# A change to a kernel

A Trainium2 kernel in raw Bass for eight cores. Each change is traced through the code before it is run; then its result is given, and at the end why.

## The inputs

From the reference program:

~~~python
kernel_name = 'mk_prb_d1_jaxref_1024_2764e6'
~~~

The reference program's inputs, by name, type and shape, before any split over the cores:

~~~text
L0_attn_x: float32 [8, 4096, 1024]
L0_attn_W_in: float32 [4192, 1024]
L0_attn_W_dt: float32 [2048, 64]
L0_attn_b_dt: float32 [2048]
L0_attn_A_log: float32 [2048, 16]
L0_attn_D: float32 [2048]
L0_attn_conv_w: float32 [2048, 1, 4]
L0_attn_conv_b: float32 [2048]
L0_attn_W_out: float32 [1024, 2048]
L0_attn_ln_g: float32 [1024]
L0_attn_ln_b: float32 [1024]
L0_ffn_CB: float32 [1024, 1024]
L0_ffn_SCB: float32 [1024]
L0_ffn_bias: float32 [1024]
~~~

## The kernel

This version passes the check below. Parts that the changes do not touch are left out, as marked.

~~~python
import math
import numpy as np
from contextlib import ExitStack
import concourse.bass as bass
import concourse.mybir as mybir
from concourse.bass_utils import run_bass_kernel_spmd
F32 = mybir.dt.float32
F32R = mybir.dt.float32r
BF16 = mybir.dt.bfloat16
AF = mybir.ActivationFunctionType
ALU = mybir.AluOpType
L, D, DI, NS, RK = 4096, 1024, 2048, 16, 64
NJ = DI // 128
NK = D // 128
T = 1024
NW = L // T
NTB = T // 128
NSTEP = NW * NJ
NG = NSTEP * NS
NB = NG // 4
EPS = 1e-5
def build_nc():
# ... lines 23 to 28 left out
    Wx = din("Wx", [NJ, 128, NK * 128])
    Wz = din("Wz", [NJ, 128, NK * 128])
    Wpre_in = din("Wpre_in", [128, NK * 96])
    Wdt_in = din("Wdt_in", [RK, DI])
    WoU = din("WoU", [6, 128, 8 * 512])
# ... lines 34 to 39 left out
    lnrow = din("lnrow", [4, D])
    out = nc.dram_tensor("out", [L, D], F32, kind="ExternalOutput").ap()
    h_WoU = dscr("h_WoU", [6, 128, 8 * 512], BF16)
    h_xnT = dscr("h_xnT", [128, NK, L], BF16)
    h_C = dscr("h_C", [NW, NS, T], BF16)
    h_yg = dscr("h_yg", [128, NJ, L], BF16)
    stk = ExitStack()
    ent = stk.enter_context
    with stk:
        def sem(name):
            return ent(nc.semaphore(name))
        def sb(name, shape, dtype):
# ... lines 52 to 71 stand in the diff
        qO = [sem("qOa"), sem("qOb"), sem("qOc")]
        qWT = sem("qWT")
        A_neg = sb("A_neg", [128, NJ * NS], F32)
# ... lines 75 to 81 stand in the diff
        identb = sb("identb", [128, 128], BF16)
        cns = sb("cns", [128, 4], F32)
        lng = sb("lng", [128, D], F32)
        lnb = sb("lnb", [128, D], F32)
# ... lines 86 to 97 stand in the diff
        st1 = sb("st1", [128, NW * NTB, 4], F32)
        dtp = [sb("dtp_a", [RK, T], BF16), sb("dtp_b", [RK, T], BF16)]
        Cev = sb("Cev", [80, 128], BF16)
        Btn = [sb("Btn_a", [128, NTB, NS], BF16), sb("Btn_b", [128, NTB, NS], BF16)]
        BD = sb("BD", [128, NS, NTB, 128], BF16)
        xs = sb("xs", [128, T + 4], F32R)
# ... lines 104 to 120 stand in the diff
        rr = sb("rr", [128, D], F32)
        ff = sb("ff", [128, D], F32)
        st2 = sb("st2", [128, 8], F32)
        pXt = [ent(nc.psum_tensor("pX_a", [128, T], F32)), ent(nc.psum_tensor("pX_b", [128, T], F32))]
        pYt = ent(nc.psum_tensor("pY_t", [128, T], F32))
        pM = ent(nc.psum_tensor("pM_t", [128, T], F32))
        M0, M1 = pM[:, 0:512], pM[:, 512:1024]
# ... lines 128 to 133 left out
        def o_step(s):
            return s - NJ if NJ <= s < NSTEP else None
        def ln2_step(s):
            q = o_step(s - 1)
            return q // 2 if q is not None and q % 2 == 1 else None
        NOQ = (NW - 1) * NJ
# ... lines 140 to 149 stand in the diff
            else:
                eng.wait_ge(qX1[2], 16 * (i - NTB + 1))
        def T_wait(eng, i):
            if i < NTB:
                eng.wait_ge(qT[i % 2], 16 * (i // 2 + 1))
            else:
                eng.wait_ge(qT[0], 16 * (NTB // 2 + i - NTB + 1))
# ... lines 157 to 162 left out
        def x2_wait(eng, i):
            if i < NOT:
                eng.wait_ge(qX2[0], 16 * (i + 1))
            else:
                k = i - NOT
                eng.wait_ge(qX2[k % 2], 16 * ((NOT if k % 2 == 0 else 0) + k // 2 + 1))
# ... lines 169 to 177 left out
        def _(sync):
            sync.dma_start(out=identf[:], in_=ident).then_inc(qC, 16)
            sync.dma_start(out=A_neg[:], in_=A_logr).then_inc(qC, 16)
            sync.dma_start(out=convw[:], in_=convw_c).then_inc(qC, 16)
            sync.dma_start(out=convb[:], in_=convb_c).then_inc(qC, 16)
            sync.dma_start(out=bdt[:], in_=bdt_c).then_inc(qC, 16)
# ... lines 184 to 191 stand in the diff
                if i + 2 < NTB:
                    sync.dma_start(out=xin_of(i)[:], in_=x[tok(i + 2), :]).then_inc(qX1[i % 2], 16)
                T_wait(sync, i)
# ... lines 195 to 211 stand in the diff
                else:
                    sync.wait_ge(qWS, 16 * 6)
                src = h_WoU[u % 6].rearrange("p (k o) -> p k o", o=512)
                sync.dma_start(out=wo[u % 2][:], in_=src).then_inc(qWO[u % 2], 16)
            for s in range(-1, NSTEP):
# ... lines 217 to 225 stand in the diff
                    if i > NTB:
                        sync.wait_ge(pLN, i)
                        sync.wait_ge(qXS[1], 16 * (i - NTB))
# ... lines 229 to 252 stand in the diff
                q = o_step(s)
                if q is not None:
                    wo_load(3 * q + 2)
# ... lines 256 to 261 stand in the diff
            sync.wait_ge(pX, NG)
            for u in range(4):
                sync.dma_start(out=wo_tail(u), in_=h_WoU[u].rearrange("p (k o) -> p k o", o=512)).then_inc(qWT, 16)
            for k in range(NTB):
                i = NOT + k
                sync.wait_ge(vO, k + 1)
                sync.dma_start(out=out[tok(i), :], in_=out_tail[k % 2][:]).then_inc(qO[k % 2], 16)
            sync.wait_ge(qO[2], 16 * NOT)
# ... lines 270 to 272 left out
        def _(tensor):
            tensor.wait_ge(qCW, 32)
            tensor.wait_ge(vC, 1)
            def ln_small(i):
                src = xnT[:, :, tok(i)] if i < NTB else xnTt[:]
# ... lines 278 to 289 left out
            def do_X(g):
# ... lines 291 to 294 left out
                if s % NJ == 0:
                    if w == 0:
                        tensor.wait_ge(vBD, n + 1)
                    else:
                        tensor.wait_ge(gBD, (w - 1) * NS + n + 1)
                if g >= 2:
                    tensor.wait_ge(vS, g - 1)
                for tb in range(NTB):
                    ins = tensor.matmul(pXt[g % 2][:, tok(tb)], dtuT[s % 2][:, tb, :], BD[:, n, tb, :], start=True, stop=True)
                ins.then_inc(pX, 1)
            def do_y(b):
                s, q = divmod(b, 4)
# ... lines 307 to 316 stand in the diff
                        hs = slice(h * 512, (h + 1) * 512)
                        ins = tensor.matmul(pYt[:, hs], identb[:], hb[b % 2][:, k, hs], start=False, stop=(q == 3 and k == 3))
                ins.then_inc(pY, 1)
            for s in range(-1, NSTEP):
                w, j = divmod(s, NJ)
                p = s + 1
                pw, pj = divmod(p, NJ)
                q = o_step(s)
                more = p < NSTEP
# ... lines 326 to 336 stand in the diff
                                tensor.wait_ge(aOY, o_step(s - 1) + 1)
                            elif s >= 0:
# ... lines 339 to 347 stand in the diff
                        tensor.wait_ge(gK, p + 1)
                        tensor.wait_ge(aXS, p + 1)
                        for h in range(2):
                            for k in range(4):
                                ins = tensor.matmul((M0, M1)[h], kdiag[:, k, :], xs[:, h * 512 + k:h * 512 + k + 512], start=(k == 0), stop=(k == 3))
                        ins.then_inc(pCV, 1)
                    if more and n == 6:
                        tensor.wait_ge(aU, p + 1)
                        if pj == 0:
                            tensor.wait_ge(aSM, NTB * (pw + 1))
                        for h in range(2):
                            ins = tensor.matmul((M0, M1)[h], Wdt[:, tok(pj)], dtp[pw % 2][:, h * 512:(h + 1) * 512], start=True, stop=True)
# ... lines 360 to 393 stand in the diff
            tensor.wait_ge(aOY, NOQ)
            tensor.wait_ge(aOF, NOQ)
            tensor.wait_ge(vS, NG)
            for k in range(NTB):
                i = NOT + k
                po, pf = pO_tail[k % 2]
# ... lines 400 to 402 left out
                for h in range(2):
                    hs = slice(h * 512, (h + 1) * 512)
                    for jj in range(NJ):
                        ins = tensor.matmul(po[:, hs], ygt_tail[k % 2][:, jj, :], wo_tail(3 * h + jj // 8)[:, jj % 8, :], start=(jj == 0), stop=(jj == 15))
                ins.then_inc(pT, 1)
                if k >= 2:
                    tensor.wait_ge(vT2, k - 1)
                for h in range(2):
                    hs = slice(h * 512, (h + 1) * 512)
                    for kk in range(NK):
                        ins = tensor.matmul(pf[:, hs], xnT[:, kk, tok(k)], wo_tail(3 * h + 2)[:, kk, :], start=(kk == 0), stop=(kk == 7))
# ... lines 414 to 423 stand in the diff
            def rstd(dst, src, mid, eps, done, k):
                scalar.activation(out=mid, in_=src, func=AF.Ln, scale=cns[:, 0:1], bias=eps).then_inc(done, 1)
                scalar.wait_ge(done, 2 * k + 1)
                scalar.activation(out=dst, in_=mid, func=AF.Exp, scale=-0.5).then_inc(done, 1)
            def rstd1(i):
                scalar.activation(out=st[:, 4:5], in_=st[:, 3:4], func=AF.Ln, scale=cns[:, 0:1], bias=cns[:, 1:2]).then_inc(aRS, 1)
                scalar.wait_ge(aRS, 2 * i + 1)
# ... lines 431 to 433 left out
            def ln_small(i):
# ... lines 435 to 437 left out
                scalar.copy(out=dtp[wb][:, tok(i % NTB)], in_=ps[0:RK, 0:128])
                if i >= 1:
                    scalar.wait_ge(qCS, 16 * i)
                scalar.copy(out=Cev[64:80, :], in_=ps[64:80, 0:128])
                scalar.copy(out=Btn[wb][:, i % NTB, :], in_=ps[:, 128:144]).then_inc(aSM, 1)
            for i in range(NTB):
# ... lines 444 to 450 stand in the diff
                    ln_small(i - 1)
# ... lines 452 to 457 stand in the diff
                pw, pj = divmod(p, NJ)
                more = p < NSTEP
                qp = o_step(s - 1)
                t1 = ln1_step(s)
                ts = lnsmall_step(s)
                t2 = ln2_step(s)
                for n in range(NS):
# ... lines 465 to 539 stand in the diff
                scalar.wait_ge(vR, k + 1)
                stats(out_tail[k % 2][:], st2, nst).then_inc(aS2, 1)
                nst += 1
                scalar.wait_ge(vT2, k + 1)
                rstd(st2[:, 5:6], st2[:, 3:4], st2[:, 4:5], cns[:, 1:2], aR2, NOT + k)
        @block.vector
        def _(vector):
            vector.memset(cns[:, 0:1], 1.0 / D)
            vector.memset(cns[:, 1:2], EPS)
# ... lines 549 to 560 stand in the diff
            vector.tensor_scalar(out=A_neg[:], in0=A_neg[:], scalar1=-1.0, scalar2=None, op0=ALU.mult).then_inc(vC, 1)
            tiny = 0
            for i in range(NTB):
                vector.wait_ge(aST, i + 1)
                vector.tensor_scalar(out=st[:, 2:3], in0=st[:, 0:1], scalar1=-1.0 / D, scalar2=None, op0=ALU.mult).then_inc(vK, 1)
                tiny += 1
# ... lines 567 to 579 left out
            def scan(g):
                s, n = divmod(g, NS)
                w, j = divmod(s, NJ)
                b = g // 4
                vector.wait_ge(pX, g + 1)
                vector.wait_ge(aE, g + 1)
                if n % 4 == 0:
                    if b >= 2:
                        vector.wait_ge(pY, b - 1)
# ... lines 589 to 595 stand in the diff
                w, j = divmod(s, NJ)
                vector.wait_ge(vS, 4 * b + 4)
                if w + 1 < NW:
# ... lines 599 to 613 stand in the diff
                po, pf = pO_tail[k % 2]
                xr, rt = xres_tail[k % 2], out_tail[k % 2]
                if k >= 2:
                    vector.wait_ge(qO[k % 2], 16 * (k // 2))
                elif k == 0:
                    vector.wait_ge(qO[2], 16 * NOT)
# ... lines 620 to 643 left out
                vector.scalar_tensor_tensor(out=rt[:], in0=rt[:], scalar=st2[:, 5:6], in1=ff[:],
                                            op0=ALU.mult, op1=ALU.add).then_inc(vK, 1)
                small += 1
                vector.wait_ge(vK, small)
                vector.wait_ge(gXB, k + 1)
                vector.tensor_tensor(out=rt[:], in0=rt[:], in1=xr[:], op=ALU.add).then_inc(vO, 1)
        @block.gpsimd
        def _(gpsimd):
# ... lines 652 to 672 stand in the diff
                p = s + 1
# ... lines 674 to 752 stand in the diff
                    gpsimd.dma_start(out=out[tok(t2), :], in_=rr[:]).then_inc(qO[2], 16)
                if t1 is not None:
                    gpsimd.wait_ge(aRS, 2 * t1 + 2)
                    gpsimd.wait_ge(gTI, t1 - NTB + 1)
                    T_wait(gpsimd, t1 - 1)
                    gpsimd.tensor_copy(out=st1[:, t1, 1:2], in_=st[:, 2:3])
                    gpsimd.tensor_scalar(out=xn[:], in0=xin[:], scalar1=st[:, 2:3], scalar2=st1[:, t1, 0:1],
                                         op0=ALU.add, op1=ALU.mult).then_inc(gXN, 1)
                if q is not None and q % 2 == 0:
                    i = q // 2
                    if i >= 1:
                        gpsimd.wait_ge(gO, i)
                    gpsimd.dma_start(out=xres[:], in_=x[tok(i), :]).then_inc(qX2[0], 16)
                nx = ln1_step(s + 1)
                if nx is not None:
# ... lines 768 to 782 stand in the diff
                i = NOT + k
                if k >= 2:
                    gpsimd.wait_ge(pT, 2 * k - 3)
                gpsimd.dma_start(out=ygt_tail[k % 2], in_=h_yg[:, :, tok(i)]).then_inc(qYT[k % 2], 16)
                if k == 0:
                    gpsimd.wait_ge(gO, NOT)
# ... lines 789 to 809 left out
        hs = slice(h * 512, (h + 1) * 512)
# ... lines 811 to 842 left out
~~~

## The check

Each version is built for the chip and then run in the instruction-level simulator with its race detector on. The run must end, and the outputs must be finite and agree with the reference within bounds. A version can fail by a data race, a semaphore race, a deadlock, NaN or inf, wrong values, a read of memory that it has not written, or a refusal by the build. The simulator fills memory that was never written with NaN and refuses most reads of bytes that still belong to an earlier tile.

## Change 1, to the kernel above

~~~diff
--- before.py
+++ after.py
@@ -52,20 +52,19 @@
             return ent(nc.sbuf_tensor(name, shape, dtype))
         pX, pY, pXS, pCV, pDT, pLN, pZ, pOU, pT = [sem(n) for n in (
             "pX", "pY", "pXS", "pCV", "pDT", "pLN", "pZ", "pOU", "pT")]
-        aC, aE, aXS, aU, aDT, aZ, aYS, aOY, aOF, aST, aRS, aSM, aS2, aR2, aSQ, aV = [sem(n) for n in (
-            "aC", "aE", "aXS", "aU", "aDT", "aZ", "aYS", "aOY", "aOF", "aST", "aRS", "aSM", "aS2", "aR2", "aSQ", "aV")]
+        aC, aE, aXS, aU, aDT, aZ, aYS, aOY, aOF, aST, aRS, aSM, aS2, aR2, aSQ, aV, aFR = [sem(n) for n in (
+            "aC", "aE", "aXS", "aU", "aDT", "aZ", "aYS", "aOY", "aOF", "aST", "aRS", "aSM", "aS2", "aR2", "aSQ", "aV", "aFR")]
         vC, vS, vK, vH, vTI, vXN, vBD, vR, vT2, vO = [sem(n) for n in (
             "vC", "vS", "vK", "vH", "vTI", "vXN", "vBD", "vR", "vT2", "vO")]
-        gK, gHU, gDT, gDTU, gYG, gBD, gTI, gXN, gR, gT2, gO, gSEQ, gXB = [sem(n) for n in (
-            "gK", "gHU", "gDT", "gDTU", "gYG", "gBD", "gTI", "gXN", "gR", "gT2", "gO", "gSEQ", "gXB")]
-        qC, qCW, qWS, qXW, qCS, qXL = [sem(n) for n in ("qC", "qCW", "qWS", "qXW", "qCS", "qXL")]
+        gK, gHU, gDT, gDTU, gYG, gBD, gTI, gXN, gR, gT2, gO, gSEQ, gXB, gFF, gLN, gDD = [sem(n) for n in (
+            "gK", "gHU", "gDT", "gDTU", "gYG", "gBD", "gTI", "gXN", "gR", "gT2", "gO", "gSEQ", "gXB", "gFF", "gLN", "gDD")]
+        qC, qCW, qWS, qXW, qCS, qXL, qLN, qWx, qWz, qYS = [sem(n) for n in (
+            "qC", "qCW", "qWS", "qXW", "qCS", "qXL", "qLN", "qWx", "qWz", "qYS")]
         qX1 = [sem("qX1a"), sem("qX1b"), sem("qX1c")]
         qT = [sem("qTa"), sem("qTb")]
         qXS = [sem("qXSa"), sem("qXSb")]
-        qW = [sem("qWa"), sem("qWb")]
-        qCB = [sem("qCBa"), sem("qCBb")]
+        qCB = [sem("qCBa"), sem("qCBb"), sem("qCBc"), sem("qCBd")]
         qDT = [sem("qDTa"), sem("qDTb")]
-        qYS = [sem("qYSa"), sem("qYSb")]
         qWO = [sem("qWOa"), sem("qWOb")]
         qYT = [sem("qYTa"), sem("qYTb")]
         qX2 = [sem("qX2a"), sem("qX2b")]
@@ -75,7 +74,6 @@
         convw = sb("convw", [128, NJ * 4], F32)
         convb = sb("convb", [128, NJ], F32)
         bdt = sb("bdt", [128, NJ], F32)
-        bdt60 = sb("bdt60", [128, NJ], F32)
         Dcol = sb("Dcol", [128, NJ], F32)
         Dhl = sb("Dhl", [128, NJ, 2], BF16)
         identf = sb("identf", [128, 128], F32)
@@ -86,12 +84,11 @@
         scb = sb("scb", [128, D], F32)
         Wpre = sb("Wpre", [128, NK, 96], BF16)
         Wdt = sb("Wdt", [RK, DI], BF16)
-        wx = [sb("wx_a", [128, NK, 128], BF16), sb("wx_b", [128, NK, 128], BF16)]
-        wz = [sb("wz_a", [128, NK, 128], BF16), sb("wz_b", [128, NK, 128], BF16)]
+        wx = sb("wx", [128, NK, 128], BF16)
+        wz = sb("wz", [128, NK, 128], BF16)
         wo = [sb("wo_a", [128, 8, 512], BF16), sb("wo_b", [128, 8, 512], BF16)]
         xin = sb("xin", [128, D], F32)
         xn = sb("xn", [128, D], BF16)
-        junk = sb("junk", [128, D], BF16)
         xnT = sb("xnT", [128, NK, T], BF16)
         xnTt = sb("xnTt", [128, NK, 128], BF16)
         st = sb("st", [128, 8], F32)
@@ -104,17 +101,16 @@
         hist = sb("hist", [128, NJ, 4], F32R)
         kdiag = sb("kdiag", [128, 4, 128], F32R)
         ddiag = [sb("ddiag_a", [128, 2, 128], BF16), sb("ddiag_b", [128, 2, 128], BF16)]
-        ut = [sb("ut_a", [128, T], BF16), sb("ut_b", [128, T], BF16)]
+        ut = sb("ut", [128, T], BF16)
         dt = [sb("dt_a", [128, T], BF16), sb("dt_b", [128, T], BF16)]
         dtu = sb("dtu", [128, T], BF16)
         dtuT = [sb("dtuT_a", [128, NTB, 128], BF16), sb("dtuT_b", [128, NTB, 128], BF16)]
         sz = [sb("sz_a", [128, T], BF16), sb("sz_b", [128, T], BF16)]
-        dA = [sb("dA_" + c, [128, T], F32) for c in "abcd"]
+        dA = [sb("dA_" + c, [128, T], F32) for c in "abc"]
         hb = [sb("hb_a", [128, 4, T], BF16), sb("hb_b", [128, 4, T], BF16)]
         carry = sb("carry", [128, NJ * NS], BF16)
-        Cbc = [sb("Cbc_a", [128, 4, T], BF16), sb("Cbc_b", [128, 4, T], BF16)]
+        Cbc = sb("Cbc", [128, NS, T], BF16)
         ysb = sb("ysb", [128, T], F32)
-        yg = [sb("yg_a", [128, T], BF16), sb("yg_b", [128, T], BF16)]
         ygt = sb("ygt", [128, NJ, 128], BF16)
         xnt = sb("xnt", [128, NK, 128], BF16)
         xres = sb("xres", [128, D], F32)
@@ -140,10 +136,12 @@
         NOT = NOQ // 2
         def tok(i):
             return slice(i * 128, (i + 1) * 128)
+        def h_C_of(i):
+            return h_C[i // NTB][:, tok(i % NTB)]
         def xin_of(i):
             return (xin, xres)[i % 2] if i < NTB else xin
         def xn_of(i):
-            return (xn, yg[0])[i % 2] if i < NTB else xn
+            return (xn, sz[0])[i % 2] if i < NTB else xn
         def x1_wait(eng, i):
             if i < NTB:
                 eng.wait_ge(qX1[i % 2], 16 * (i // 2 + 1))
@@ -184,8 +182,6 @@
             sync.dma_start(out=Dcol[:], in_=D_c).then_inc(qC, 16)
             for i in range(2):
                 sync.dma_start(out=xin_of(i)[:], in_=x[tok(i), :]).then_inc(qX1[i % 2], 16)
-            for r, dst in enumerate((lng, lnb, scb, ff)):
-                sync.dma_start(out=dst[:], in_=lnrow[r:r + 1, :].to_broadcast([128, D])).then_inc(qC, 16)
             for i in range(NTB):
                 sync.wait_ge(vXN, i + 1)
                 sync.dma_start_transpose(out=xnT[:, :, tok(i)], in_=xn_of(i)[:]).then_inc(qT[i % 2], 16)
@@ -195,17 +191,16 @@
                 sync.dma_start(out=h_xnT[:, :, tok(i)], in_=xnT[:, :, tok(i)]).then_inc(qXS[0], 16)
                 if i >= 1:
                     sync.wait_ge(aSM, i)
-                    sync.dma_start(out=h_C[(i - 1) // NTB][:, tok((i - 1) % NTB)], in_=Cev[64:80, :]).then_inc(qCS, 16)
+                    sync.dma_start(out=h_C_of(i - 1), in_=Cev[64:80, :]).then_inc(qCS, 16)
             sync.wait_ge(aSM, NTB)
-            sync.dma_start(out=h_C[0][:, tok(NTB - 1)], in_=Cev[64:80, :]).then_inc(qCS, 16)
-            def cbc_load(b):
-                w, q = b // (4 * NJ), b % 4
-                if b % (4 * NJ) == 0:
+            sync.dma_start(out=h_C_of(NTB - 1), in_=Cev[64:80, :]).then_inc(qCS, 16)
+            def cbc_load(w, q):
+                if q == 0:
                     sync.wait_ge(qCS, 16 * NTB * (w + 1))
-                if b >= 2:
-                    sync.wait_ge(vH, b - 1)
+                if w >= 1:
+                    sync.wait_ge(vH, 4 * (NJ * w - 1) + q + 1)
                 src = h_C[w][4 * q:4 * q + 4, :].unsqueeze(0).to_broadcast([128, 4, T])
-                sync.dma_start(out=Cbc[b % 2][:], in_=src).then_inc(qCB[b % 2], 16)
+                sync.dma_start(out=Cbc[:, 4 * q:4 * q + 4, :], in_=src).then_inc(qCB[q], 16)
             def wo_load(u):
                 if u >= 2:
                     sync.wait_ge(pOU, u - 1)
@@ -217,9 +212,10 @@
                 w, j = divmod(s, NJ)
                 p = s + 1
                 if s == -1:
-                    cbc_load(0)
-                if s >= 0:
-                    cbc_load(4 * s + 1)
+                    for q in range(4):
+                        cbc_load(0, q)
+                if s >= 1 and j == 0:
+                    cbc_load(w, 3)
                 i = ln1_step(s - 1)
                 if i is not None:
                     sync.wait_ge(gXN, i - NTB + 1)
@@ -229,24 +225,17 @@
                     sync.dma_start_transpose(out=xnTt[:], in_=xn[:]).then_inc(qT[0], 16)
                     T_wait(sync, i)
                     sync.dma_start(out=h_xnT[:, :, tok(i)], in_=xnTt[:]).then_inc(qXS[1], 16)
-                if s >= 0:
-                    cbc_load(4 * s + 2)
+                if j == NJ - 1 and 0 <= s and w + 1 < NW:
+                    cbc_load(w + 1, 0)
+                    cbc_load(w + 1, 1)
+                if i is not None:
+                    sync.wait_ge(aSM, i + 1)
+                    sync.dma_start(out=h_C_of(i), in_=Cev[64:80, :]).then_inc(qCS, 16)
                 if p < NSTEP:
                     sync.wait_ge(gDTU, p + 1)
                     if p >= 2:
                         sync.wait_ge(pX, 16 * (p - 1))
                     sync.dma_start_transpose(out=dtuT[p % 2][:], in_=dtu[:]).then_inc(qDT[p % 2], 16)
-                if s >= 0:
-                    cbc_load(4 * s + 3)
-                if i is not None:
-                    sync.wait_ge(aSM, i + 1)
-                    sync.dma_start(out=h_C[i // NTB][:, tok(i % NTB)], in_=Cev[64:80, :]).then_inc(qCS, 16)
-                if j == NJ - 2 and 0 <= s and w + 1 < NW:
-                    sync.wait_ge(pZ, p + 1)
-                    sync.wait_ge(qXS[1], 16 * NTB * (w + 1))
-                    sync.dma_start(out=xnT[:], in_=h_xnT[:, :, (w + 1) * T:(w + 2) * T]).then_inc(qXW, 16)
-                if 0 <= s and 4 * s + 4 < NB:
-                    cbc_load(4 * s + 4)
                 if s == NJ - 1:
                     wo_load(0)
                     wo_load(1)
@@ -256,6 +245,12 @@
                     if q + 1 < NOQ:
                         wo_load(3 * q + 3)
                         wo_load(3 * q + 4)
+                if j == NJ - 1 and 0 <= s and w + 1 < NW:
+                    cbc_load(w + 1, 2)
+                if j == NJ - 2 and 0 <= s and w + 1 < NW:
+                    sync.wait_ge(pZ, p + 1)
+                    sync.wait_ge(qXS[1], 16 * NTB * (w + 1))
+                    sync.dma_start(out=xnT[:], in_=h_xnT[:, :, (w + 1) * T:(w + 2) * T]).then_inc(qXW, 16)
             for u in (4, 5):
                 sync.wait_ge(pOU, 3 * NOQ)
                 sync.dma_start(out=wo_tail(u), in_=h_WoU[u].rearrange("p (k o) -> p k o", o=512)).then_inc(qWT, 16)
@@ -307,10 +302,11 @@
                 if q == 0:
                     if s >= 1:
                         tensor.wait_ge(aYS, s)
+                    tensor.wait_ge(gDD, s + 1)
                     for h in range(2):
                         hs = slice(h * 512, (h + 1) * 512)
                         for r in range(2):
-                            tensor.matmul(pYt[:, hs], ddiag[s % 2][:, r, :], ut[s % 2][:, hs], start=(r == 0), stop=False)
+                            tensor.matmul(pYt[:, hs], ddiag[s % 2][:, r, :], ut[:, hs], start=(r == 0), stop=False)
                 tensor.wait_ge(vH, b + 1)
                 for k in range(4):
                     for h in range(2):
@@ -326,11 +322,9 @@
                 for n in range(NS):
                     if 0 <= 16 * s + n + 1 < NG:
                         do_X(16 * s + n + 1)
-                    if s >= 0 and n % 4 == 1 and 4 * s + n // 4 >= 1:
-                        do_y(4 * s + n // 4 - 1)
                     if more and n in (0, 1, 2):
                         if n == 0:
-                            tensor.wait_ge(qW[p % 2], 32 * (p // 2 + 1))
+                            tensor.wait_ge(qWx, 16 * (p + 1))
                             if pw >= 1 and pj == 0:
                                 tensor.wait_ge(qXW, 16 * pw)
                             if o_step(s - 1) is not None:
@@ -339,9 +333,9 @@
                                 tensor.wait_ge(aZ, p)
                         if n == 1 and o_step(s - 1) is not None:
                             tensor.wait_ge(aOF, o_step(s - 1) + 1)
+                        h = 0 if n == 0 else 1
                         for k in range(*((0, 8), (0, 4), (4, 8))[n]):
-                            h = 0 if n == 0 else 1
-                            ins = tensor.matmul((M0, M1)[h], wx[p % 2][:, k, :], xnT[:, k, h * 512:(h + 1) * 512], start=(k == 0), stop=(k == NK - 1))
+                            ins = tensor.matmul((M0, M1)[h], wx[:, k, :], xnT[:, k, h * 512:(h + 1) * 512], start=(k == 0), stop=(k == NK - 1))
                         if n == 2:
                             ins.then_inc(pXS, 1)
                     if more and n == 4:
@@ -360,34 +354,38 @@
                         ins.then_inc(pDT, 1)
                     i = lnsmall_step(s)
                     if n == 7 and i is not None:
-                        tensor.wait_ge(aDT, p + 1)
+                        if more:
+                            tensor.wait_ge(aFR, p + 1)
                         ln_small(i)
                     if more and n in (8, 9, 10):
                         if n == 8:
-                            tensor.wait_ge(aDT, p + 1)
+                            tensor.wait_ge(qWz, 16 * (p + 1))
+                            tensor.wait_ge(aFR, p + 1)
                             if i is not None:
                                 tensor.wait_ge(aSM, i + 1)
                         h = 0 if n == 8 else 1
                         for k in range(*{8: (0, 8), 9: (0, 4), 10: (4, 8)}[n]):
-                            ins = tensor.matmul((M0, M1)[h], wz[p % 2][:, k, :], xnT[:, k, h * 512:(h + 1) * 512], start=(k == 0), stop=(k == NK - 1))
+                            ins = tensor.matmul((M0, M1)[h], wz[:, k, :], xnT[:, k, h * 512:(h + 1) * 512], start=(k == 0), stop=(k == NK - 1))
                         if n == 10:
                             ins.then_inc(pZ, 1)
-                    if q is not None and n in (12, 13, 14, 15):
-                        if n == 12:
+                    if q is not None and n in (11, 12, 13, 14):
+                        if n == 11:
                             if more:
                                 tensor.wait_ge(aZ, p + 1)
                             yt_wait(tensor, q // 2)
                             tensor.wait_ge(qXL, 16 * (q // 2 + 1))
-                        u = 3 * q + {12: 0, 13: 1, 14: 1, 15: 2}[n]
+                        u = 3 * q + {11: 0, 12: 1, 13: 2, 14: 2}[n]
                         tensor.wait_ge(qWO[u % 2], 16 * (u // 2 + 1))
-                        for k in range(*{12: (0, 8), 13: (0, 4), 14: (4, 8), 15: (0, 8)}[n]):
-                            if n == 15:
+                        for k in range(*{11: (0, 8), 12: (0, 8), 13: (0, 4), 14: (4, 8)}[n]):
+                            if n >= 13:
                                 ins = tensor.matmul(M1, xnt[:, k, :], wo[u % 2][:, k, :], start=(k == 0), stop=(k == 7))
                             else:
                                 jj = k + 8 * (u % 3)
                                 ins = tensor.matmul(M0, ygt[:, jj, :], wo[u % 2][:, k, :], start=(jj == 0), stop=(jj == 15))
                         if n != 13:
                             ins.then_inc(pOU, 1)
+                    if s >= 0 and n % 4 == 1 and 4 * s + n // 4 >= 1:
+                        do_y(4 * s + n // 4 - 1)
             do_y(NB - 1)
             tensor.wait_ge(qWT, 16 * 6)
             tensor.wait_ge(aYS, NSTEP)
@@ -414,10 +412,10 @@
                 ins.then_inc(pT, 1)
         @block.scalar
         def _(scalar):
-            scalar.wait_ge(qC, 16 * 10)
+            scalar.wait_ge(qC, 16 * 6)
             scalar.wait_ge(vC, 1)
             scalar.activation(out=A_neg[:], in_=A_neg[:], func=AF.Exp).then_inc(aC, 1)
-            def stats(src, dst, k):
+            def stats(src, dst, k, junk=xn):
                 scalar.activation(out=junk[:], in_=src, func=AF.Square, accum_out=dst[:, 1:2]).then_inc(aSQ, 1)
                 scalar.wait_ge(aSQ, k + 1)
                 return scalar.activation(out=junk[:], in_=src, func=AF.Identity, accum_out=dst[:, 0:1])
@@ -444,7 +442,9 @@
                 x1_wait(scalar, i)
                 if i >= 1:
                     scalar.wait_ge(vXN, i)
-                stats(xin_of(i)[:], st, i).then_inc(aST, 1)
+                if i >= 2:
+                    T_wait(scalar, i - 2)
+                stats(xin_of(i)[:], st, i, xn_of(i)).then_inc(aST, 1)
                 scalar.wait_ge(vTI, i + 1)
                 rstd1(i)
                 if i >= 1:
@@ -452,6 +452,7 @@
             ln_small(NTB - 1)
             scalar.wait_ge(vC, 2)
             nst = NTB
+            last_T = NTB - 2
             for s in range(-1, NSTEP + 1):
                 w, j = divmod(s, NJ)
                 p = s + 1
@@ -465,75 +466,74 @@
                     g = 16 * s + n
                     if 0 <= g < NG:
                         if n == 0:
-                            scalar.wait_ge(gDT, 2 * s + 2)
-                        if g >= 4:
-                            scalar.wait_ge(vS, g - 3)
-                        scalar.activation(out=dA[g % 4][:], in_=dt[s % 2][:], func=AF.Exp,
+                            scalar.wait_ge(gDT, s + 1)
+                        if g >= 3:
+                            scalar.wait_ge(vS, g - 2)
+                        scalar.activation(out=dA[g % 3][:], in_=dt[s % 2][:], func=AF.Exp,
                                           scale=A_neg[:, j * NS + n:j * NS + n + 1]).then_inc(aE, 1)
+                    if n == 1 and qp is not None:
+                        scalar.wait_ge(pOU, 3 * qp + 2)
+                        if qp >= 1:
+                            scalar.wait_ge(gR, qp)
+                        scalar.activation(out=ff[:, 0:512], in_=M0, func=AF.Identity, scale=st1[:, qp // 2, 2:3],
+                                          bias=st1[:, qp // 2, 1:2]).then_inc(aOY, 1)
                     if n == 2 and qp is not None:
-                        h = qp % 2
-                        hs = slice(h * 512, (h + 1) * 512)
-                        scalar.wait_ge(pOU, 3 * qp + 2)
-                        if qp >= 2:
-                            scalar.wait_ge(qO[2], 16 * (qp // 2))
-                        scalar.activation(out=rr[:, hs], in_=M0, func=AF.Identity, scale=st1[:, qp // 2, 2:3],
-                                          bias=st1[:, qp // 2, 1:2]).then_inc(aOY, 1)
-                    if n == 3 and qp is not None:
-                        h = qp % 2
-                        hs = slice(h * 512, (h + 1) * 512)
                         scalar.wait_ge(pOU, 3 * qp + 3)
-                        if qp >= 2:
-                            scalar.wait_ge(gO, qp // 2)
-                        scalar.copy(out=ff[:, hs], in_=M1).then_inc(aOF, 1)
-                    if n == 5 and s >= 1:
+                        if qp >= 1:
+                            scalar.wait_ge(gFF, qp)
+                        scalar.copy(out=ff[:, 512:1024], in_=M1).then_inc(aOF, 1)
+                    if n == 4 and s >= 1:
                         scalar.wait_ge(pY, 4 * s)
-                        if s >= 2:
-                            scalar.wait_ge(gYG, s - 1)
+                        scalar.wait_ge(aDT, s + 1)
                         scalar.copy(out=ysb[:], in_=pYt[:]).then_inc(aYS, 1)
-                    if n == 6 and more:
+                    if n == 5 and more:
                         scalar.wait_ge(pXS, p + 1)
                         if p >= 1:
                             scalar.wait_ge(pCV, p)
                             scalar.wait_ge(gHU, p)
                         scalar.copy(out=xs[:, 3:3 + T], in_=pM[:]).then_inc(aXS, 1)
-                    if n == 7 and t2 is not None:
-                        scalar.wait_ge(gR, t2 + 1)
+                    if n == 6 and t2 is not None:
+                        scalar.wait_ge(gR, 2 * t2 + 2)
+                        T_wait(scalar, last_T)
                         stats(rr[:], st2, nst).then_inc(aS2, 1)
                         nst += 1
-                    if n == 8 and more:
+                    if n == 7 and more:
                         scalar.wait_ge(pCV, p + 1)
-                        if p >= 2:
-                            scalar.wait_ge(pY, 4 * (p - 2) + 1)
-                            scalar.wait_ge(gDTU, p - 1)
-                        scalar.activation(out=ut[p % 2][:], in_=pM[:], func=AF.Silu,
+                        if p >= 1:
+                            scalar.wait_ge(pY, 4 * (p - 1) + 1)
+                            scalar.wait_ge(gDTU, p)
+                        scalar.activation(out=ut[:], in_=pM[:], func=AF.Silu,
                                           bias=convb[:, pj:pj + 1]).then_inc(aU, 1)
-                    if n == 10 and more:
+                    if n == 9 and more:
                         scalar.wait_ge(pDT, p + 1)
-                        if p >= 2:
-                            scalar.wait_ge(gDTU, p - 1)
+                        if s >= 1:
+                            scalar.wait_ge(gYG, s)
+                        scalar.activation(out=ysb[:], in_=pM[:], func=AF.Abs, bias=bdt[:, pj:pj + 1]).then_inc(aV, 1)
                         if p >= 1:
                             scalar.wait_ge(qDT[(p - 1) % 2], 16 * ((p - 1) // 2 + 1))
-                        scalar.activation(out=dtu[:], in_=pM[:], func=AF.Relu,
-                                          bias=bdt60[:, pj:pj + 1]).then_inc(aV, 1)
+                        scalar.activation(out=dtu[:], in_=pM[:], func=AF.Relu, bias=bdt[:, pj:pj + 1]).then_inc(aFR, 1)
+                    if n == 10 and more:
                         scalar.wait_ge(aV, 2 * p + 1)
-                        scalar.activation(out=pM[:], in_=pM[:], func=AF.Exp, bias=bdt[:, pj:pj + 1]).then_inc(aV, 1)
+                        scalar.activation(out=ysb[:], in_=ysb[:], func=AF.Exp, scale=-1.0).then_inc(aV, 1)
                         scalar.wait_ge(aV, 2 * p + 2)
-                        scalar.activation(out=dt[p % 2][:], in_=pM[:], func=AF.Ln, bias=cns[:, 2:3]).then_inc(aDT, 1)
-                    if n == 11 and ts is not None:
+                        scalar.activation(out=dt[p % 2][:], in_=ysb[:], func=AF.Ln, bias=cns[:, 2:3]).then_inc(aDT, 1)
+                    if n == 10 and ts is not None:
                         ln_small(ts)
+                    if n == 11 and t2 is not None:
+                        scalar.wait_ge(gT2, t2 + 1)
+                        rstd(st2[:, 5:6], st2[:, 3:4], st2[:, 4:5], st1[:, t2, 3:4], aR2, t2)
                     if n == 12 and t1 is not None:
                         x1_wait(scalar, t1)
+                        T_wait(scalar, last_T)
                         stats(xin[:], st, nst).then_inc(aST, 1)
                         nst += 1
-                    if n == 13 and t2 is not None:
-                        scalar.wait_ge(gT2, t2 + 1)
-                        rstd(st2[:, 5:6], st2[:, 3:4], st2[:, 4:5], st1[:, t2, 3:4], aR2, t2)
-                    if n == 14 and more:
+                        last_T = t1
+                    if n == 13 and more:
                         scalar.wait_ge(pZ, p + 1)
                         if p >= 2:
-                            scalar.wait_ge(gYG, p - 1)
+                            scalar.wait_ge(qYS, 16 * (p - 1))
                         scalar.activation(out=sz[p % 2][:], in_=pM[:], func=AF.Silu).then_inc(aZ, 1)
-                    if n == 15 and t1 is not None:
+                    if n == 14 and t1 is not None:
                         scalar.wait_ge(gTI, t1 - NTB + 1)
                         rstd1(t1)
             for k in range(NTB):
@@ -549,12 +549,9 @@
             vector.memset(cns[:, 2:3], 1.0)
             vector.memset(cns[:, 3:4], math.log(EPS))
             vector.memset(hist[:].bitcast(F32).rearrange("p a b -> p (a b)"), 0.0)
-            vector.wait_ge(qC, 16 * 10)
+            vector.wait_ge(qC, 16 * 6)
             vector.tensor_copy(out=identb[:], in_=identf[:])
-            vector.tensor_copy(out=Dhl[:, :, 0], in_=Dcol[:])
-            vector.tensor_scalar(out=bdt60[:], in0=bdt[:], scalar1=60.0, scalar2=None, op0=ALU.subtract)
-            vector.tensor_scalar(out=scb[:], in0=scb[:], scalar1=1.0 / 127.0, scalar2=None, op0=ALU.mult)
-            vector.tensor_tensor(out=lnb[:], in0=lnb[:], in1=ff[:], op=ALU.add).then_inc(vC, 1)
+            vector.tensor_copy(out=Dhl[:, :, 0], in_=Dcol[:]).then_inc(vC, 1)
             vector.wait_ge(vC, 1)
             vector.tensor_tensor(out=Dhl[:, :, 1], in0=Dcol[:], in1=Dhl[:, :, 0], op=ALU.subtract)
             vector.wait_ge(aC, 1)
@@ -589,7 +586,7 @@
                     if w >= 1:
                         vector.wait_ge(vK, tiny + b - 4 * NJ + 1)
                 first = 0.0 if w == 0 else carry[:, j * NS + n:j * NS + n + 1]
-                vector.tensor_tensor_scan(out=hb[b % 2][:, n % 4, :], data0=dA[g % 4][:], data1=pXt[g % 2][:],
+                vector.tensor_tensor_scan(out=hb[b % 2][:, n % 4, :], data0=dA[g % 3][:], data1=pXt[g % 2][:],
                                           initial=first, op0=ALU.mult, op1=ALU.add).then_inc(vS, 1)
             def times_C(b):
                 s, q = divmod(b, 4)
@@ -599,15 +596,17 @@
                     c0 = j * NS + 4 * q
                     vector.tensor_copy(out=carry[:, c0:c0 + 4], in_=hb[b % 2][:, :, T - 1]).then_inc(vK, 1)
                     vector.wait_ge(vK, tiny + b + 1)
-                vector.wait_ge(qCB[b % 2], 16 * (b // 2 + 1))
+                if j == 0:
+                    vector.wait_ge(qCB[q], 16 * (w + 1))
                 vector.tensor_tensor(out=hb[b % 2][:].rearrange("p a b -> p (a b)"),
                                      in0=hb[b % 2][:].rearrange("p a b -> p (a b)"),
-                                     in1=Cbc[b % 2][:].rearrange("p a b -> p (a b)"), op=ALU.mult).then_inc(vH, 1)
+                                     in1=Cbc[:, 4 * q:4 * q + 4, :].rearrange("p a b -> p (a b)"), op=ALU.mult).then_inc(vH, 1)
             for g in range(NG):
                 scan(g)
                 if g % 4 == 0 and g >= 4:
                     times_C(g // 4 - 1)
             times_C(NB - 1)
+            vector.wait_ge(gLN, 1)
             small = tiny + NB - 4 * NJ
             for k in range(NTB):
                 i = NOT + k
@@ -652,21 +651,29 @@
             gpsimd.dma_start(out=Wpre[:], in_=Wpre_in.rearrange("p (k c) -> p k c", c=96)).then_inc(qCW, 16)
             gpsimd.dma_start(out=Wdt[:], in_=Wdt_in).then_inc(qCW, 16)
             seq = 0
-            def w_load(p):
-                if p >= 2:
-                    gpsimd.wait_ge(pZ, p - 1)
-                j = p % NJ
-                gpsimd.dma_start(out=wx[p % 2][:], in_=Wx[j].rearrange("p (k c) -> p k c", c=128)).then_inc(qW[p % 2], 16)
-                gpsimd.dma_start(out=wz[p % 2][:], in_=Wz[j].rearrange("p (k c) -> p k c", c=128)).then_inc(qW[p % 2], 16)
+            def wx_load(p):
+                if p >= 1:
+                    gpsimd.wait_ge(pXS, p)
+                gpsimd.dma_start(out=wx[:], in_=Wx[p % NJ].rearrange("p (k c) -> p k c", c=128)).then_inc(qWx, 16)
+            def wz_load(p):
+                if p >= 1:
+                    gpsimd.wait_ge(pZ, p)
+                gpsimd.dma_start(out=wz[:], in_=Wz[p % NJ].rearrange("p (k c) -> p k c", c=128)).then_inc(qWz, 16)
+            def build_BD(s, n0, n1):
+                w = s // NJ
+                for n in range(n0, n1):
+                    gpsimd.wait_ge(pX, 16 * s + n + 1)
+                    gpsimd.tensor_tensor(out=BD[:, n, :, :], in0=identb[:].unsqueeze(1).to_broadcast([128, NTB, 128]),
+                                         in1=Btn[(w + 1) % 2][:, :, n].unsqueeze(2).to_broadcast([128, NTB, 128]),
+                                         op=ALU.mult).then_inc(gBD, 1)
             def row_stats(t, done):
                 gpsimd.tensor_scalar(out=t[:, 2:3], in0=t[:, 0:1], scalar1=-1.0 / D, scalar2=0.0,
                                      op0=ALU.mult, op1=ALU.add).then_inc(gSEQ, 1)
                 gpsimd.wait_ge(gSEQ, seq + 1)
                 gpsimd.tensor_scalar(out=t[:, 3:4], in0=t[:, 0:1], scalar1=t[:, 2:3], scalar2=t[:, 1:2],
                                      op0=ALU.mult, op1=ALU.add).then_inc(done, 1)
-            w_load(0)
-            for u in range(6):
-                gpsimd.dma_start(out=h_WoU[u], in_=WoU[u]).then_inc(qWS, 16)
+            wx_load(0)
+            wz_load(0)
             gpsimd.wait_ge(vC, 2)
             for s in range(-1, NSTEP + 1):
                 w, j = divmod(s, NJ)
@@ -674,79 +681,88 @@
                 pw, pj = divmod(p, NJ)
                 more = p < NSTEP
                 q = o_step(s)
+                qp = o_step(s - 1)
                 t1 = ln1_step(s)
                 t2 = ln2_step(s)
+                turn = j == NJ - 1 and 0 <= s and w + 1 < NW
                 if more:
                     if p >= 1:
                         gpsimd.wait_ge(pCV, p)
                     gpsimd.tensor_tensor(out=kdiag[:], in0=identf[:].unsqueeze(1).to_broadcast([128, 4, 128]),
                                          in1=convw[:, 4 * pj:4 * pj + 4].unsqueeze(2).to_broadcast([128, 4, 128]), op=ALU.mult)
+                    if p >= 1:
+                        gpsimd.wait_ge(gHU, p)
+                    gpsimd.tensor_copy(out=xs[:, 0:3], in_=hist[:, pj, 0:3]).then_inc(gK, 1)
                     if p >= 2:
                         gpsimd.wait_ge(pY, 4 * (p - 2) + 1)
                     gpsimd.tensor_tensor(out=ddiag[p % 2][:], in0=identb[:].unsqueeze(1).to_broadcast([128, 2, 128]),
-                                         in1=Dhl[:, pj, :].unsqueeze(2).to_broadcast([128, 2, 128]), op=ALU.mult)
-                    if p >= 1:
-                        gpsimd.wait_ge(gHU, p)
-                    gpsimd.tensor_copy(out=xs[:, 0:3], in_=hist[:, pj, 0:3]).then_inc(gK, 1)
-                if p + 1 < NSTEP:
-                    w_load(p + 1)
-                if t2 is not None:
-                    gpsimd.wait_ge(aOY, 2 * t2 + 2)
-                    x2_wait(gpsimd, t2)
-                    gpsimd.tensor_tensor(out=rr[:], in0=xres[:], in1=rr[:], op=ALU.add).then_inc(gR, 1)
+                                         in1=Dhl[:, pj, :].unsqueeze(2).to_broadcast([128, 2, 128]), op=ALU.mult).then_inc(gDD, 1)
+                if qp is not None:
+                    i, h = divmod(qp, 2)
+                    hs = slice(h * 512, (h + 1) * 512)
+                    x2_wait(gpsimd, i)
+                    if h == 0 and i >= 1:
+                        gpsimd.wait_ge(qO[2], 16 * i)
+                    gpsimd.wait_ge(aOY, qp + 1)
+                    gpsimd.tensor_tensor(out=rr[:, hs], in0=xres[:, hs], in1=ff[:, 0:512], op=ALU.add).then_inc(gR, 1)
+                    gpsimd.wait_ge(aOF, qp + 1)
+                    gpsimd.tensor_tensor(out=ff[:, 512:1024], in0=ff[:, 512:1024], in1=scb[:, hs], op=ALU.mult)
+                    gpsimd.wait_ge(gR, qp + 1)
+                    gpsimd.tensor_tensor(out=xres[:, hs], in0=xres[:, hs], in1=lnb[:, hs], op=ALU.add).then_inc(gSEQ, 1)
+                    seq += 1
+                    gpsimd.wait_ge(gSEQ, seq)
+                    gpsimd.tensor_tensor(out=xres[:, hs], in0=xres[:, hs], in1=ff[:, 512:1024], op=ALU.add).then_inc(gFF, 1)
                 if more:
                     gpsimd.wait_ge(gK, p + 1)
                     gpsimd.wait_ge(aXS, p + 1)
                     gpsimd.tensor_copy(out=hist[:, pj, 0:3], in_=xs[:, T:T + 3]).then_inc(gHU, 1)
+                if p + 1 < NSTEP:
+                    wx_load(p + 1)
+                if turn:
+                    build_BD(s, 0, 2)
                 if 1 <= s:
                     gpsimd.wait_ge(aYS, s)
                     gpsimd.wait_ge(aZ, s)
-                    if s >= 3:
-                        gpsimd.wait_ge(qYS[(s - 1) % 2], 16 * ((s - 1) // 2))
                     pv = s - 1
                     vw, vj = divmod(pv, NJ)
-                    gpsimd.tensor_tensor(out=yg[pv % 2][:], in0=ysb[:], in1=sz[pv % 2][:], op=ALU.mult).then_inc(gYG, 1)
+                    gpsimd.tensor_tensor(out=sz[pv % 2][:], in0=ysb[:], in1=sz[pv % 2][:], op=ALU.mult).then_inc(gYG, 1)
                     gpsimd.wait_ge(gYG, s)
-                    gpsimd.dma_start(out=h_yg[:, vj, vw * T:(vw + 1) * T], in_=yg[pv % 2][:]).then_inc(qYS[pv % 2], 16)
+                    gpsimd.dma_start(out=h_yg[:, vj, vw * T:(vw + 1) * T], in_=sz[pv % 2][:]).then_inc(qYS, 16)
                 if q is not None and q % 2 == 0:
                     i = q // 2
                     if i >= 1:
                         gpsimd.wait_ge(pOU, 3 * q)
                     if i % NTB == 0:
-                        gpsimd.wait_ge(qYS[0], 16 * (NJ // 2) * (i // NTB + 1))
-                        gpsimd.wait_ge(qYS[1], 16 * (NJ // 2) * (i // NTB + 1))
+                        gpsimd.wait_ge(qYS, 16 * NJ * (i // NTB + 1))
                     if i == 0:
                         gpsimd.wait_ge(qXS[0], 16 * NTB)
                     gpsimd.dma_start(out=ygt[:], in_=h_yg[:, :, tok(i)]).then_inc(qYT[0], 16)
                     gpsimd.dma_start(out=xnt[:], in_=h_xnT[:, :, tok(i)]).then_inc(qXL, 16)
+                if turn:
+                    build_BD(s, 2, 5)
                 if t2 is not None:
                     gpsimd.wait_ge(aS2, t2 + 1)
                     row_stats(st2, gT2)
                     seq += 1
                 if more:
                     gpsimd.wait_ge(aDT, p + 1)
-                    gpsimd.tensor_scalar(out=dt[p % 2][:], in0=dt[p % 2][:], scalar1=60.0, scalar2=None,
-                                         op0=ALU.min).then_inc(gDT, 1)
-                    gpsimd.wait_ge(gDT, 2 * p + 1)
                     gpsimd.tensor_tensor(out=dt[p % 2][:], in0=dt[p % 2][:], in1=dtu[:], op=ALU.add).then_inc(gDT, 1)
-                    gpsimd.wait_ge(gDT, 2 * p + 2)
-                    gpsimd.tensor_tensor(out=dtu[:], in0=dt[p % 2][:], in1=ut[p % 2][:], op=ALU.mult).then_inc(gDTU, 1)
+                    gpsimd.wait_ge(gDT, p + 1)
+                    gpsimd.tensor_tensor(out=dtu[:], in0=dt[p % 2][:], in1=ut[:], op=ALU.mult).then_inc(gDTU, 1)
                 if t1 is not None:
                     gpsimd.wait_ge(aST, t1 + 1)
                     row_stats(st, gTI)
                     seq += 1
+                if turn:
+                    build_BD(s, 5, 9)
                 if t2 is not None:
-                    gpsimd.wait_ge(aOF, 2 * t2 + 2)
-                    gpsimd.tensor_tensor(out=ff[:], in0=ff[:], in1=scb[:], op=ALU.mult)
-                    gpsimd.tensor_tensor(out=xres[:], in0=xres[:], in1=lnb[:], op=ALU.add)
                     gpsimd.wait_ge(aR2, 2 * t2 + 2)
+                    gpsimd.wait_ge(gFF, 2 * t2 + 2)
                     gpsimd.tensor_scalar(out=rr[:], in0=rr[:], scalar1=st2[:, 2:3], scalar2=st2[:, 5:6],
                                          op0=ALU.add, op1=ALU.mult).then_inc(gSEQ, 1)
                     gpsimd.wait_ge(gSEQ, seq + 1)
                     gpsimd.tensor_tensor(out=rr[:], in0=rr[:], in1=lng[:], op=ALU.mult).then_inc(gSEQ, 1)
-                    gpsimd.wait_ge(gSEQ, seq + 2)
-                    gpsimd.tensor_tensor(out=rr[:], in0=rr[:], in1=ff[:], op=ALU.add).then_inc(gSEQ, 1)
-                    seq += 3
+                    seq += 2
                     gpsimd.wait_ge(gSEQ, seq)
                     gpsimd.tensor_tensor(out=rr[:], in0=rr[:], in1=xres[:], op=ALU.add).then_inc(gO, 1)
                     gpsimd.wait_ge(gO, t2 + 1)
@@ -768,15 +784,22 @@
                     if nx > NTB:
                         gpsimd.wait_ge(gXN, nx - NTB)
                     gpsimd.dma_start(out=xin[:], in_=x[tok(nx), :]).then_inc(qX1[2], 16)
-                if j == NJ - 1 and 0 <= s and w + 1 < NW:
-                    gpsimd.wait_ge(aSM, NTB * (w + 2))
-                    for n in range(NS):
-                        gpsimd.wait_ge(pX, 16 * s + n + 1)
-                        gpsimd.tensor_tensor(out=BD[:, n, :, :], in0=identb[:].unsqueeze(1).to_broadcast([128, NTB, 128]),
-                                             in1=Btn[(w + 1) % 2][:, :, n].unsqueeze(2).to_broadcast([128, NTB, 128]),
-                                             op=ALU.mult).then_inc(gBD, 1)
-            gpsimd.wait_ge(qYS[0], 16 * (NSTEP // 2))
-            gpsimd.wait_ge(qYS[1], 16 * (NSTEP // 2))
+                if p + 1 < NSTEP:
+                    wz_load(p + 1)
+                if s in (1, 3, 5, 7, 9, 11):
+                    u = s // 2
+                    gpsimd.dma_start(out=h_WoU[u], in_=WoU[u]).then_inc(qWS, 16)
+                if s == 2:
+                    for r, dst in enumerate((lng, lnb, scb, ff)):
+                        gpsimd.dma_start(out=dst[:], in_=lnrow[r:r + 1, :].to_broadcast([128, D])).then_inc(qLN, 16)
+                if s == 4:
+                    gpsimd.wait_ge(qLN, 16 * 4)
+                    gpsimd.tensor_scalar(out=scb[:], in0=scb[:], scalar1=1.0 / 127.0, scalar2=0.0, op0=ALU.mult, op1=ALU.add)
+                    gpsimd.tensor_tensor(out=lnb[:], in0=lnb[:], in1=ff[:], op=ALU.add).then_inc(gLN, 1)
+                    gpsimd.wait_ge(gLN, 1)
+                if turn:
+                    build_BD(s, 9, NS)
+            gpsimd.wait_ge(qYS, 16 * NSTEP)
             gpsimd.wait_ge(pY, NB)
             gpsimd.wait_ge(pOU, 3 * NOQ)
             for k in range(NTB):
~~~

### Trace

1. Hunks in order.
 - Semaphores: `aFR`, `gFF`, `gLN`, `gDD`, `qLN`, `qWx`, `qWz` are added; `qYS` becomes one and `qCB` four.
 - SBUF: `bdt60`, `junk` and `yg` go; `wx`, `wz` and `ut` become single; `dA` has three buffers; `Cbc` holds 16 rows.
 - `xn_of` uses `sz[0]` for odd prologue tiles.
 - Sync: the constant rows leave the start; `cbc_load(w, q)` runs once per window; the `h_C` store moves ahead of the dtu transpose; the `xnT` reload moves last.
 - Tensor: `do_y` moves to the end of each n; `aFR` replaces `aDT` at n = 7 and 8; the output matmuls move to n = 11 to 14.
 - Scalar: softplus now goes through `ysb`; `ff` halves stage M0 and M1; the slots of n shift.
 - Vector: fewer constants, a `gLN` wait, `Cbc` waits at j == 0.
 - GpSimd: `wx_load`, `wz_load`, `build_BD` in pieces, per-half residuals, `sz` multiplied in place, constants at s == 2 and 4.

2. Space per partition. Freed: 64 (`bdt60`) + 2048 (`junk`) + 2048 (`wx`) + 2048 (`wz`) + 2048 (`ut`) + 4096 (`dA`) + 4096 (`yg`) = 16448. Added: `Cbc` from 16384 to 32768, so 16384. Net is 64 bytes less, so it fits if the earlier version fitted.

3. Constants. Is `qC` at 96 right? Six loads remain: identf, A_neg, convw, convb, bdt, Dcol. Yes. lng, lnb, scb and ff load at s == 2 and `qLN` is awaited at 64 at s == 4, before the residual steps start at s = 17, and the vector tail waits `gLN`. The `qWS` loads for u = 0 to 5 are issued at s = 1 to 11, before `wo_load(0)` at s = 15.

4. `Cbc`. For the turn at s = 15, `cbc_load(1, 0)` waits vH 4*(16-1)+1 = 61, which follows scan(244); `cbc_load(1, 1)` waits 62, after scan(248). Neither needs the transpose behind it, since X for step 16 is first issued at n = 15. Could `qCS` at 16*16 wait for a store later in sync? The `xnT` reload at j == 14 already waits for all eight `qXS[1]` stores, so the tiles are handled by step 14. Closed.

5. `build_BD` lost its `aSM` wait. Is Btn complete? The dtu transpose of step 14 or earlier sits behind `sync.wait_ge(aSM, i + 1)`, so the last scalar `ln_small` belongs to step 14 or earlier. GpSimd waits `aXS, p + 1` in step 15 before `build_BD(s, 0, 2)`, and that copy follows `ln_small` on ScalarE, whose queue the Trainium skill (PSUM page) calls strict FIFO. Ordered.

6. dA ring. Writing g = 3 into slot 0 waits `vS` ≥ 1, scan(0) done. The vector reads `dA[g % 3]`. Consistent.

7. `ut` and `sz`. `ut` for p waits `pY` 4(p-1)+1 and `gDTU` p: both readers of the old value. At s = 5, `pY` 21 comes from `do_y(20)` at tensor n = 5, before tensor's n = 6 wait on `aU`; no cycle. `sz[p % 2]` waits `qYS` 16*(p-1), that is, stores 0 to p-2.

8. Residual halves. `ff[:, 0:512]` is rewritten after `gR` qp, `ff[:, 512:1024]` after `gFF` qp. `gR` and `gFF` reach 2*t2+2 within the step that needs them. pOU increments at n = 11, 12 and 14, three per q, and matches `3 * qp + 2` and `3 * qp + 3`.

9. PSUM `pM`. The Relu's `aFR` follows the Abs on the same queue; both reads of pM end before tensor's n = 8 writes. Abs at n = 9 waits `gYG` s, which needs `aYS` s at n = 4, earlier on the same queue. No cycle in a middle step.

10. `ysb` is now shared, and the copy at n = 4 gained a wait:
`if n == 4 and s >= 1:` / `scalar.wait_ge(pY, 4 * s)` / `scalar.wait_ge(aDT, s + 1)`.
The only increment of `aDT` is the Ln at `if n == 10 and more:`, with `more = p < NSTEP` and p = s + 1. Step -1 makes it 1, and after step s it is s + 2 while more holds. First trip, s = 1: needs 2, made by step 0. Middle, s = 30: needs 31, made by step 29. s = 63: needs 64, made by step 62 (p = 63).

11. Last trip. Does the scalar loop reach s = 64? `for s in range(-1, NSTEP + 1):` with NSTEP = 4*16 = 64 does. At s = 63, p = 64 and `more` is false, so `aDT` stays at 64. At s = 64 the wait asks for 65. The old copy waited here on `pY` 256 and `gYG` 63, both reachable. The new wait has no `more` guard and no other engine raises `aDT`.

12. Consequence: ScalarE stops before the final `ysb` copy, so `aYS` stays at 63. GpSimd at s = 64 waits `aYS` 64 and tensor waits `aYS, NSTEP` before the tail. Every engine with tail work stalls. Nothing in the schedule can alter the count.

13. Remaining places: `gSEQ` counts in the t2 part add two and match `seq += 2`; `T_wait(scalar, last_T)` starts at tile 6, `qT[0]` ≥ 64, which is reached. No earlier certain fault appears on the printed lines.

14. Ranking: the certain fault is ScalarE's wait for `aDT` 65 against a maximum of 64 at the final drain step. Earlier suspicions closed. The forecast is that the run will stall at s = 64 and be reported as a deadlock.

Verdict before the run: it deadlocks (chance of passing: 3 in 100).

### Result

The version deadlocked.

~~~text
DeadlockException: Deadlock detected!
simulate(): machine quiescent with 5 timeline(s) still parked — deadlock:
  Core 0: ACT is stuck at I-23146 (EventSemaphore, just before kernel.py:488): aDT (Sem113) is 64 and must be >= 65. Everything found on this core that adds to it has run; ACT I-23079 (Activation, kernel.py:519) is the last in program order.
  Core 0: PE is stuck at I-18153 (EventSemaphore, just after kernel.py:314): aYS (Sem115) is 63 and must be >= 64. ACT I-23147 (TensorCopy, kernel.py:488) would add 1, but comes 1 instruction after I-23146, where ACT is stuck.
  Core 0: PL is stuck at I-30549 (EventSemaphore, just before kernel.py:728): aYS (Sem115) is 63 and must be >= 64. ACT I-23147 (TensorCopy, kernel.py:488) would add 1, but comes 1 instruction after I-23146, where ACT is stuck.
  Core 0: SP is stuck at I-826 (EventSemaphore, just before kernel.py:263): vO (Sem135) is 0 and must be >= 1. DVE I-27764 (TensorTensor, kernel.py:648) would add 1, but comes 19 instructions after I-27745, where DVE is stuck; 7 more instructions would add to it.
  Core 0: DVE is stuck at I-27745 (EventSemaphore, just before kernel.py:622): qOc (Sem183) is 368 and must be >= 384. PL I-30566 (DMACopy, kernel.py:769) would add 16, but comes 17 instructions after I-30549, where PL is stuck.
~~~

## Trying a fix

Steps 10 to 12 found this fault: ACT needs `aDT` 65 while it stays 64; PE and PL wait for `aYS` 64, and SP and DVE wait behind them. Beside it, the change dropped the copy's `gYG` wait: at s = 64 no Abs of step 63 supplies `gYG` 63, so the repair must.

~~~diff
--- before.py
+++ after.py
@@ -485,5 +485,8 @@
                     if n == 4 and s >= 1:
                         scalar.wait_ge(pY, 4 * s)
-                        scalar.wait_ge(aDT, s + 1)
+                        if s < NSTEP:
+                            scalar.wait_ge(aDT, s + 1)
+                        else:
+                            scalar.wait_ge(gYG, s - 1)
                         scalar.copy(out=ysb[:], in_=pYt[:]).then_inc(aYS, 1)
                     if n == 5 and more:
~~~

The last Ln belongs to step 62, and the copy at s = 63 already waits for its `aDT` 64. At s = 64 the copy waits for `gYG` 63 instead, which GpSimd makes in step 63 from `aYS` 63 and `aZ` 63, so no cycle arises and the read of `ysb` precedes its rewrite. No space is added. The remaining risk is the tail, which the deadlock kept from running and whose buffer views are partly left out. Chance of passing: 77 in 100.

The patched version passed the check.

The run confirms the repaired end: the patched version completed and its outputs passed, though it was not run on a chip. The patch cures the fault. It gives up neither the shared `ysb` nor an overlap, since `aDT` 64 is already awaited at s = 63. The `gYG` branch was not tested alone, so no run proves that it is needed. The printed lines show no other place to mend.

## Why change 1 failed

The rule that decides the case is that a wait must not exceed the sum of the increments to its semaphore. It comes from the code and the message.

Before the change `ysb` was written in the step loop by the copy alone and softplus ran through `pM`, so the copy needed no `aDT` wait and its own waits held on the drain trip too.

A chip would hang too, because the Trainium skill's page on hangs lists unsatisfiable semaphore waits as a cause.

The trace in hindsight. The forecast was right, and by the true cause. Steps 10 and 11 decided it, and step 12 matches the parked `aYS` waits of PE and PL.

Step 11 named the old `gYG` 63 wait but did not test its loss. At s = 64 the scalar's last `gYG` wait was for 62, in the Abs of step 62; the patched version waits for 63 there, which orders the last copy after GpSimd's read. Whether its absence would have been reported was not run. Steps 4 and 5 lean on `ln1_step` and `lnsmall_step`, whose definitions are left out. The patched version keeps the lines that these steps judged, so the check settles them for the simulator only.

To carry over. When a wait is added to a block that also runs on drain trips past the last producing trip, compare its threshold at the final trip with the total number of increments, and check that any wait it replaces is still covered there.
